# A change to a kernel

A Trainium2 kernel in raw Bass. Each change is traced through the code before it is run; then its result is given, and at the end why.

## The inputs

From the reference program:

~~~python
kernel_name = 'mk_prb_d1_jaxref_r8_114a4e'
~~~

The reference program's inputs, by name, type and shape:

~~~text
L0_attn_x: float32 [4, 512, 256]
L0_attn_wq: float32 [256, 2048]
L0_attn_w_down: float32 [256, 128]
L0_attn_w_up: float32 [128, 4096]
L0_attn_wo: float32 [2048, 256]
L0_ffn_gate_w: float32 [8, 256]
L0_ffn_w1: float32 [8, 256, 176]
L0_ffn_w2: float32 [8, 176, 256]
L0_ffn_w3: float32 [8, 256, 176]
L0_ffn_sw1: float32 [256, 176]
L0_ffn_sw2: float32 [176, 256]
L0_ffn_sw3: float32 [256, 176]
~~~

## The kernel

This version passes the check below. Parts that the changes do not touch are left out, as marked.

~~~python
from contextlib import ExitStack
import concourse.bass as bass
import numpy as np
from concourse import mybir
B, T, D = 4, 512, 256
H, DH, DL = 16, 128, 128
E, HID, TOP_K = 8, 176, 2
ROUTED_SCALE = 2.5
ROPE_BASE = 10000.0
EPS = 1e-5
SCALE = DH ** -0.5
P = 128
KD = D // P
NT = T // P
TT = B * NT
PAIRS = H // 2
HIDDEN = (E + 1) * HID
HTILES = -(-HIDDEN // P)
FPAIRS = -(-HTILES // 2)
SLOTS = H * B
# ... lines 21 to 33 stand in the diff
FCOLS = W13 + W2C
PART = [slice(0, W13), slice(W13, FCOLS)]
F32 = mybir.dt.float32
F32R = mybir.dt.float32r
BF16 = mybir.dt.bfloat16
U32 = mybir.dt.uint32
I32 = mybir.dt.int32
ALU = mybir.AluOpType
ACT = mybir.ActivationFunctionType
AX = mybir.AxisListType
# ... lines 44 to 52 left out
    return list(zip(edges, edges[1:]))
def moe_attention_kernel(nc, x_d, attn_d, ffn_d, wdown_d, gate_d, cos_d, sin_d, mask_d, ident_d,
                         iota_d, sel_d, out_d):
    with ExitStack() as ctx:
        def sb(name, shape, dt=F32):
            return ctx.enter_context(nc.sbuf_tensor(name, shape, dt))
        def ps(name, shape):
# ... lines 60 to 67 stand in the diff
        xn_lo = sb("xn_lo", [P, KD, B * T], F32R)
        ct_hi = sb("ct_hi", [P, B * T], F32R)
# ... lines 70 to 76 stand in the diff
        ident = sb("ident", [P, P])
        raw_a = sb("raw_a", [P, ATTN_COLS])
        raw_f = sb("raw_f", [P, FCOLS])
        split = sb("split", [P, W13], F32R)
        xs_hi = sb("xs_hi", [P, D], F32R)
        xs_lo = sb("xs_lo", [P, D], F32R)
        g_hi = sb("g_hi", [P, 2 * P], F32R)
# ... lines 84 to 87 left out
        m_hi = sb("m_hi", [P, 2, 2 * D], F32R)
        m_lo = sb("m_lo", [P, 2, 2 * D], F32R)
        qk_hi = sb("qk_hi", [P, 2, 2, T], F32R)
        qk_lo = sb("qk_lo", [P, 2, 2, T], F32R)
        swapped = sb("swapped", [P, 2, T])
        rot = sb("rot", [P, 2, T])
        probs = sb("probs", [P, 2, PROBS])
        pt_hi = sb("pt_hi", [P, PROBS], F32R)
        pt_lo = sb("pt_lo", [P, PROBS], F32R)
        u_hi = sb("u_hi", [P, T], F32R)
        u_lo = sb("u_lo", [P, T], F32R)
# ... lines 99 to 105 stand in the diff
        ysb = sb("ysb", [P, 2, D])
        bn = sb("bn", [P, NT, 6])
        mv = sb("mv", [P, TT, 2])
        std = sb("std", [P, TT])
        rstd = sb("rstd", [P, 3, TT])
        gate_r = sb("gate_r", [P, KD, E])
        gate = sb("gate", [P, KD, 2 * E], F32R)
        iota = sb("iota", [P, E])
        iota_e = sb("iota_e", [P, E])
        steps_r = sb("steps_r", [P, 2, E])
        steps_t = sb("steps_t", [P, 5, E])
        pick = sb("pick", [P, TOP_K, TT, E])
        best = sb("best", [P, TOP_K, TT])
        best_e = sb("best_e", [P, TT])
        topw = sb("topw", [P, TOP_K, TT])
        tsum = sb("tsum", [P, 2, TT])
        chosen = sb("chosen", [P, TT * E], BF16)
        before = sb("before", [P, P], BF16)
# ... lines 124 to 131 stand in the diff
        qk_bank = ps("qk_proj", [P, T])
        f_bank = ps("ffn", [P, T])
        out_bank = [ps(f"out_acc{i}", [P, 2, D]) for i in range(2)]
        ld_x, ld_const = [sem(f"ld_x{b}") for b in range(B)], sem("ld_const")
        ld_table, ld_a = sem("ld_table"), sem("ld_a")
        ld_raw, st_part = sem("ld_raw"), [sem(f"st_part{n}") for n in range(3)]
        ld_xs, st_y = [sem(f"ld_xs{i}") for i in range(2)], [sem(f"st_y{i}") for i in range(2)]
        ld_w13, ld_w2 = sem("ld_w13"), sem("ld_w2")
        st_zero, st_rows, ld_rows = sem("st_zero"), sem("st_rows"), [sem(f"ld_rows{g}") for g in range(GROUPS)]
        st_out = sem("st_out")
        stats, var_ok, std_ok = sem("stats"), sem("var_ok"), sem("std_ok")
        inv_step = sem("inv_step")
        xn_ok, xt_ok, xhi_ok, xlo_ok = sem("xn_ok"), sem("xt_ok"), sem("xhi_ok"), sem("xlo_ok")
        wd_hi_ok, wd_lo_ok = sem("wd_hi_ok"), sem("wd_lo_ok")
        ct_ok, cthi_ok, ctlo_ok = sem("ct_ok"), sem("cthi_ok"), sem("ctlo_ok")
        c_ok, chi_ok, clo_ok = sem("c_ok"), sem("chi_ok"), sem("clo_ok")
        logit_ok, lcopy_ok, lsum_ok, tanh_ok = sem("logit_ok"), sem("lcopy_ok"), sem("lsum_ok"), sem("tanh_ok")
# ... lines 149 to 154 stand in the diff
        sh_hi_ok, sh_lo_ok = sem("sh_hi_ok"), sem("sh_lo_ok")
        proj_ok, swap_ok = sem("proj_ok"), sem("swap_ok")
        cosm_ok, sinm_ok, rot_ok, rhi_ok, rlo_ok = ([sem(f"{n}_{x}") for x in "qk"] for n in (
            "cosm_ok", "sinm_ok", "rot_ok", "rhi_ok", "rlo_ok"))
        score_ok, max_ok, exp_ok, rsum_ok = sem("score_ok"), sem("max_ok"), sem("exp_ok"), sem("rsum_ok")
        pt_ok, pthi_ok, ptlo_ok = sem("pt_ok"), sem("pthi_ok"), sem("ptlo_ok")
        w_ok, uhi_ok, ulo_ok = sem("w_ok"), sem("uhi_ok"), sem("ulo_ok")
        d_ok, add_ok = sem("d_ok"), sem("add_ok")
        fx_ok, xshi_ok, xslo_ok = sem("fx_ok"), sem("xshi_ok"), sem("xslo_ok")
        hu_ok, th_ok, gated_ok, g_ok = sem("hu_ok"), sem("th_ok"), sem("gated_ok"), sem("g_ok")
        gt_ok, ghi_ok, glo_ok = sem("gt_ok"), sem("ghi_ok"), sem("glo_ok")
        y_ok, yev_ok, ysh_ok, yadd_ok = sem("y_ok"), sem("yev_ok"), sem("ysh_ok"), sem("yadd_ok")
        N_CONST, N_TABLE = 4, 3
# ... lines 168 to 182 stand in the diff
            return ap.bitcast(F32)
        def need(eng, semaphore, value):
            if value > 0:
                eng.wait_ge(semaphore, value)
        def flat(ap):
            return ap.rearrange("p t e -> p (t e)")
        def exists(m):
            return 0 <= m < SLOTS
        def where(m):
            return (m // 8) % 2, (m % 8) // 2, m % 2
        def prep(s):
            q, r = s // 8 + 1, s % 8
            return (q, r) if s >= 0 and q < PAIRS else (None, None)
        def ffn_tile(s):
            return s - F_AT - sum(g < s for g in GAPS) if F_AT <= s <= F_LAST and s not in GAPS else None
        def routed(f):
            return f - STILES if f is not None and f >= STILES else None
        def pro_batch(s):
            return s + LEAD + 1 if 0 <= s + LEAD + 1 < B else None
        LOGITS_AT, PICK_AT, PLACE_AT = -1, 0, 2
        RAW_DMAS = [0]
        for e in (E, *range(E)):
            RAW_DMAS.append(RAW_DMAS[-1] + 2 * len(cuts(e * HID, HID, 2 * P)))
            RAW_DMAS.append(RAW_DMAS[-1] + sum(len(cuts(e * HID + n, m, P)) for n, m in ((0, P), (P, HID - P))))
# ... lines 207 to 216 stand in the diff
        def late(m):
# ... lines 218 to 226 stand in the diff
            def expert_up(e):
                up = raw_f[:, 0:W13].rearrange("p (k w n) -> p k w n", k=KD, w=2)
                for a, z in cuts(e * HID, HID, 2 * P):
                    for w, base in enumerate((W1, W3)):
                        src = ffn_d[a // (2 * P)][:, base:base + 2 * D].rearrange("p (k n) -> p k n", k=KD)
                        at = a % (2 * P)
                        sp.dma_start(up[:, :, w, a - e * HID:z - e * HID],
                                     src[:, :, at:at + z - a]).then_inc(ld_raw, 16)
            def expert_down(e):
                for c in range(2):
                    first, rows = e * HID + c * P, min(P, HID - c * P)
                    for a, z in cuts(first, rows, P):
                        src = ffn_d[a // (2 * P)][a % P:a % P + z - a, W2 + a // P % 2 * D:W2 + a // P % 2 * D + D]
                        sp.dma_start(raw_f[a - first:z - first, W13 + c * D:W13 + c * D + D], src).then_inc(ld_raw, 16)
            for b in range(B):
                sp.dma_start(acc[:, NT * b:NT * b + NT, :],
# ... lines 243 to 248 left out
                    sp.dma_start(raw_a[:, :], attn_d[0]).then_inc(ld_a, 16)
            sp.dma_start(cos_t[:, :], cos_d).then_inc(ld_table, 16)
            sp.dma_start(sin_t[:, :], sin_d).then_inc(ld_table, 16)
            sp.dma_start(mask[:, :], mask_d).then_inc(ld_table, 16)
            sp.wait_ge(zero_ok, 3)
            expert_up(E)
            expert_down(E)
# ... lines 256 to 262 stand in the diff
                sp.wait_ge(m_ok, q)
                sp.dma_start(raw_a[:, :], attn_d[q]).then_inc(ld_a, 16)
            def expert_step(n):
                if n > 0:
                    to = ws_d[(n - 1) // 2].rearrange("p (a c) -> p a c", a=2)
                    c = PART[(n - 1) % 2]
                    sp.wait_ge(part_hi_ok, n)
# ... lines 270 to 277 left out
                        sp.wait_ge(st_part[n % 2 + 1], 16 * (n // 2))
                    (expert_up, expert_down)[n % 2](n // 2)
            def rows_in(t):
                if t >= RTILES:
                    return
                if t == 0:
# ... lines 284 to 289 stand in the diff
                if t >= RTILES:
                    return
                f = STILES + t
                if part == 0:
                    if t == 0:
                        sp.wait_ge(place_ok, 2)
                        sp.wait_ge(st_part[0], 16 * 2 * E)
                        sp.wait_ge(st_part[1], 16 * E)
                        sp.wait_ge(st_part[2], 16 * E)
                    owner_reg[0] = sp.value_load(owner[0:1, t:t + 1], min_val=0, max_val=E - 1)
                    sp.wait_ge(hu_ok, f)
                else:
                    sp.wait_ge(y_ok, f)
# ... lines 303 to 311 stand in the diff
                if s == -LEAD:
                    expert_step(0)
                for n in part_steps(s):
                    expert_step(n + 1)
                q, r = prep(s)
                if s == -1:
# ... lines 318 to 323 stand in the diff
                if f == STILES - 1:
                    rows_in(0)
                    rows_in(1)
                t = routed(f)
                if t is not None:
                    rows_in(t + 2)
# ... lines 330 to 337 stand in the diff
                sp.dma_start(out_d[b].rearrange("(i p) d -> p i d", p=P),
                             acc[:, NT * b:NT * b + NT, :]).then_inc(st_out, 16)
            sp.wait_ge(st_out, 16 * B)
        @block.tensor
        def _(pe):
            def product(out, pairs, start, stop, **kw):
# ... lines 344 to 350 left out
            def value_output(bank):
                for hp in range(2):
                    last = pe.matmul(bank[:, hp * D:hp * D + D], raw_a[:, WUV + hp * DL:WUV + hp * DL + DL],
                                     raw_a[:, WO + hp * D:WO + hp * D + D], start=True, stop=True)
                last.then_inc(m_ok, 1)
            def x_rows(b, k, bank):
                for i in range(NT):
                    pe.wait_ge(xn_ok, NT * b + i + 1)
                    last = pe.transpose(bank[:, i * P:i * P + P], xn[:, NT * b + i, k * P:k * P + P], ident[:, :])
# ... lines 360 to 372 left out
            def logits(b):
                for i in range(NT):
                    t = b * T + i * P
                    c = (NT * b + i) * 2 * E
                    for j, (a, k) in enumerate((a, k) for a in (xn_hi, xn_lo) for k in range(KD)):
# ... lines 378 to 380 left out
            def ranks():
                pe.wait_ge(chosen_ok, 1)
                pe.wait_ge(add_ok, 2)
                pe.matmul(rank_bank[:, 0:TT * E], before[:, :], chosen[:, :], start=True, stop=True)
                pe.matmul(rank_bank[:, TT * E:2 * TT * E], ones[:, :], chosen[:, :], start=True,
# ... lines 386 to 391 left out
            def project(m, which):
# ... lines 393 to 400 left out
                if which == 0:
                    if m == 0:
                        pe.wait_ge(xlo_ok, KD)
                    need(pe, swap_ok, 2 * m)
                    need(pe, cosm_ok[1], m)
# ... lines 406 to 416 left out
            def scores(m, i):
# ... lines 418 to 424 left out
                need(pe, exp_ok, 4 * m + k - 1)
# ... lines 426 to 429 left out
            def transposes(m, j):
# ... lines 431 to 436 left out
                if late(m) and (j or late(m - 1)):
                    if not late(m - 1) and j == 1:
                        pe.wait_ge(yev_ok, RTILES)
                    pe.wait_ge(ptlo_ok, 4 * m + j - 1)
                else:
                    need(pe, ptlo_ok, 4 * m + j)
# ... lines 443 to 447 left out
            def weighted(m, j):
                if not exists(m):
                    return
                if j == 0:
                    need(pe, ulo_ok, m)
                if m == 0:
                    pe.wait_ge(clo_ok, B)
                pe.wait_ge(ptlo_ok, 4 * m + j + 1)
# ... lines 456 to 460 left out
            def head_output(m, h):
# ... lines 462 to 464 left out
                if h == 0:
                    pe.wait_ge(ulo_ok, m + 1)
                    pe.wait_ge(m_lo_ok, m // 8 + 1)
                    if m % 8 == 3 and m // 8 + 1 < PAIRS:
# ... lines 469 to 474 left out
                need(pe, add_ok, NT * (m - 1) + 2 * h + 2)
                c = slice(hp * D, hp * D + D)
                for n in range(2):
                    t = slice((2 * h + n) * P, (2 * h + n + 1) * P)
                    last = product(out_bank[h][:, n, :], [((u_hi[:, t], u_lo[:, t]), (m_hi[:, par, c], m_lo[:, par, c]))],
                                   n == 0, n == 1, skip_group_check=True)
                last.then_inc(d_ok, 1)
            def bank_free(f):
                if f <= STILES:
                    need(pe, ysh_ok, f)
                else:
                    pe.wait_ge(yev_ok, f - STILES)
            def sorted_rows(f):
                t = routed(f)
                if t is None:
                    return
                bank_free(f)
                pe.wait_ge(ld_xs[t % 2], 16 * (t // 2 + 1))
                for k in range(KD):
                    last = pe.transpose(f_bank[:, k * P:k * P + P], xs[:, t % 2, k * P:k * P + P], ident[:, :])
                last.then_inc(fx_ok, 1)
            def hidden(f):
                if f is None:
                    return
                t = routed(f)
                if t is None:
# ... lines 501 to 512 left out
            def hidden_rows(f):
                if f is None:
# ... lines 515 to 519 left out
            def expert_output(f):
                if f is None:
                    return
                t = routed(f)
                pe.wait_ge(glo_ok, f + 1)
                if t is not None:
                    pe.wait_ge(ld_w2, 16 * (t + 1))
                w = [(wt[:, 0, W13 + c * D:W13 + c * D + D], wt[:, 1, W13 + c * D:W13 + c * D + D]) for c in range(2)]
                x = [(g_hi[:, c * P:c * P + P], g_lo[:, c * P:c * P + P]) for c in range(2)]
                product(f_bank[:, 0:D], list(zip(x, w)), True, True).then_inc(y_ok, 1)
            def batch_rows(s):
                b = pro_batch(s)
                if b is None:
# ... lines 533 to 536 left out
            def batch_latents(s):
                b = pro_batch(s)
                if b is None:
# ... lines 540 to 542 left out
                need(pe, ctlo_ok, b)
# ... lines 544 to 546 left out
            for s in range(-LEAD, SLOTS):
                f = ffn_tile(s)
# ... lines 549 to 561 left out
                if s > -LEAD:
# ... lines 563 to 572 left out
                if s == -LEAD:
# ... lines 574 to 581 left out
        def _(ac):
            def m_parts(p_count, parity, bank):
                ac.wait_ge(m_ok, p_count)
# ... lines 585 to 606 left out
            std_of(1, slice(NT, TT))
            def batch_latents(b):
                if b is None:
# ... lines 610 to 612 left out
            def copy_logits():
                ac.wait_ge(logit_ok, B)
                ac.activation(flat(logit), logit_bank[:, 0:TT * 2 * E], ACT.Copy).then_inc(lcopy_ok, 1)
# ... lines 616 to 623 left out
            def expert_parts(n):
                ac.wait_ge(ld_raw, 16 * RAW_DMAS[n + 1])
                need(ac, st_part[0], 16 * n)
                c = PART[n % 2]
                ac.activation(split[:, 0:c.stop - c.start], raw_f[:, c], ACT.Copy).then_inc(part_hi_ok, 1)
            def swap(m, which):
# ... lines 630 to 632 left out
                need(ac, rot_ok[which], m)
# ... lines 634 to 637 left out
            def rot_parts(m, which):
# ... lines 639 to 641 left out
                need(ac, score_ok, 4 * (m - 1))
                ac.activation(qk_hi[:, m % 2, which, :], rot[:, which, :], ACT.Copy).then_inc(rhi_ok[which], 1)
            def exps(m, i):
# ... lines 645 to 648 left out
                if k == 0:
                    need(ac, pt_ok, 4 * (m - 1))
                    need(ac, rsum_ok, m - 3)
# ... lines 652 to 663 left out
            def u_parts(m):
                if not exists(m):
                    return
                need(ac, d_ok, 2 * m)
                ac.wait_ge(w_ok, 4 * (m + 1))
                ac.activation(u_hi[:, :], u_bank[:, :], ACT.Copy).then_inc(uhi_ok, 1)
            def sorted_parts(f):
                t = routed(f)
                if t is None:
                    return
                need(ac, hu_ok, f)
                ac.wait_ge(fx_ok, t + 1)
                ac.activation(xs_hi[:, :], f_bank[:, 0:D], ACT.Copy).then_inc(xshi_ok, 1)
            def tanh(f):
                if f is None:
                    return
                need(ac, gated_ok, f)
                ac.wait_ge(hu_ok, f + 1)
                ac.activation(th[:, :], f_bank[:, 0:HID], ACT.Tanh, scale=0.5).then_inc(th_ok, 1)
            def g_parts(f):
                if f is None:
                    return
                need(ac, y_ok, f)
                ac.wait_ge(gt_ok, f + 1)
                ac.activation(g_hi[:, :], f_bank[:, 0:2 * P], ACT.Copy).then_inc(ghi_ok, 1)
            def result(f):
                t = routed(f)
                if t is None:
                    return
                need(ac, st_y[t % 2], 16 * (t // 2))
                ac.wait_ge(y_ok, f + 1)
                ac.activation(ysb[:, t % 2, :], f_bank[:, 0:D], ACT.Copy).then_inc(yev_ok, 1)
            def weights(s):
                q, r = prep(s)
                if r == 2:
                    need(ac, proj_ok, 16 * (q - 1))
                    ac.wait_ge(ld_a, 16 * (q + 1))
                    ac.activation(wa_hi[:, q % 2, :], raw_a[:, 0:WUV], ACT.Copy).then_inc(wa_hi_ok, 1)
                if r == 3:
                    need(ac, d_ok, 16 * (q - 1))
                    m_parts(q + 1, q % 2, out_bank[0][:, :, :].rearrange("p n d -> p (n d)"))
            for s in range(-LEAD, SLOTS):
                f, b, b1 = ffn_tile(s), pro_batch(s), pro_batch(s - 1)
                result(ffn_tile(s - 1))
# ... lines 708 to 719 left out
                if s > -LEAD:
# ... lines 721 to 730 left out
                if s == -LEAD:
                    shared_parts()
                    batch_latents(b1)
                if s == LOGITS_AT:
                    copy_logits()
                if b is not None:
                    x_high(b, 0, u_bank)
                    x_high(b, 1, pt_bank)
        @block.gpsimd
# ... lines 740 to 746 stand in the diff
            pool.wait_ge(ld_const, 16 * N_CONST)
            pool.tensor_scalar(iota_e[:, :], iota[:, :], 1.0, -float(E), ALU.mult, ALU.add).then_inc(const_ok, 1)
            for n in range(2):
                pool.tensor_scalar(steps_r[:, n, :], iota[:, :], float(P), float(n * E * P), ALU.mult,
                                   ALU.add).then_inc(const_ok, 1)
            for n in range(5):
                pool.tensor_scalar(steps_t[:, n, :], iota[:, :], 1.0, float(n * E), ALU.mult,
                                   ALU.add).then_inc(const_ok, 1)
# ... lines 755 to 765 left out
            def sin_product(m, which):
# ... lines 767 to 771 left out
                pool.tensor_tensor(swapped[:, which, :], swapped[:, which, :], sin_t[:, :],
                                   ALU.mult).then_inc(sinm_ok[which], 1)
            def rotate(m, which):
# ... lines 775 to 778 left out
                pool.tensor_tensor(rot[:, which, :], rot[:, which, :], swapped[:, which, :],
                                   ALU.add).then_inc(rot_ok[which], 1)
            def rot_parts(m, which):
                if not exists(m):
                    return
                pool.wait_ge(rhi_ok[which], m + 1)
                pool.tensor_tensor(qk_lo[:, m % 2, which, :], rot[:, which, :], f32(qk_hi[:, m % 2, which, :]),
                                   ALU.subtract).then_inc(rlo_ok[which], 1)
            def scatter(n):
                k, t = divmod(n, TT)
# ... lines 789 to 808 stand in the diff
                rotate(s + 3, 1)
                rot_parts(s + 3, 0)
                rot_parts(s + 3, 1)
                sin_product(s + 4, 0)
                if s == -LEAD:
                    shared_parts()
                if r == 2:
# ... lines 816 to 823 stand in the diff
        def _(ve):
            steps = {"route": 0, "inv": 0, "adds": 0, "shared": 0, "back": 0}
            def step(ins):
                steps["route"] += 1
                ins.then_inc(route_step, 1)
                ve.wait_ge(route_step, steps["route"])
            def variance(b):
                ve.wait_ge(ld_x[b], 16)
                need(ve, inv_step, b)
                for i in range(NT):
                    last = ve.bn_stats(bn[:, i, :], acc[:, NT * b + i, :])
                last.then_inc(stats, 1)
                ve.wait_ge(stats, b + 1)
                for i in range(NT):
                    last = ve.bn_aggr(mv[:, NT * b + i, :], bn[:, i, :])
                last.then_inc(inv_step, 1)
            def guarded(n, t, b):
                ve.wait_ge(inv_step, b)
                ve.tensor_scalar(rstd[:, 0, t], mv[:, t, 1], EPS, None, ALU.add).then_inc(var_ok, 1)
            def inverse_std(n, t):
                v, r, m = (rstd[:, k, t] for k in range(3))
                ve.wait_ge(std_ok, n + 1)
                step(ve.reciprocal(r, std[:, t]))
                step(ve.tensor_tensor(m, v, r, ALU.mult))
                step(ve.tensor_tensor(m, m, r, ALU.mult))
                step(ve.tensor_scalar(m, m, -0.5, 1.5, ALU.mult, ALU.add))
# ... lines 850 to 856 stand in the diff
                ve.tensor_tensor(xn_lo[:, k, b * T:b * T + T], bank[:, :],
                                 f32(xn_hi[:, k, b * T:b * T + T]), ALU.subtract).then_inc(xlo_ok, 1)
            def latent_low(b, bank):
                ve.wait_ge(cthi_ok, b + 1)
                ve.tensor_tensor(ct_lo[:, b * T:b * T + T], bank,
                                 f32(ct_hi[:, b * T:b * T + T]), ALU.subtract).then_inc(ctlo_ok, 1)
# ... lines 863 to 883 left out
            guarded(1, slice(NT, TT), B)
            m_parts(1, 0, f_bank[:, :])
            inverse_std(1, slice(NT, TT))
            normalised(1)
            def batch_latents(b):
                if b is None:
                    return
# ... lines 891 to 896 stand in the diff
            all_t = [P, TT, E]
            numbers = iota_e[:, :].unsqueeze(1).to_broadcast(all_t)
            def route_scores():
                ve.wait_ge(tanh_ok, 1)
                ve.wait_ge(const_ok, 3 + 1 + 2 + 5)
                step(ve.tensor_scalar(score[:, :, :], score[:, :, :], 0.5, 0.5, ALU.mult, ALU.add))
            def route_best(k):
                of = (score, work)[k]
                step(ve.tensor_reduce(best[:, k, :], of[:, :, :], AX.X, ALU.max))
                step(ve.tensor_tensor(pick[:, k, :, :], of[:, :, :],
                                      best[:, k, :].unsqueeze(2).to_broadcast(all_t), ALU.is_equal))
                step(ve.tensor_tensor(pick[:, k, :, :], pick[:, k, :, :], numbers, ALU.mult))
            def route_pick(k):
                step(ve.tensor_reduce(best_e[:, :], pick[:, k, :, :], AX.X, ALU.min))
                step(ve.tensor_tensor(pick[:, k, :, :], numbers, best_e[:, :].unsqueeze(2).to_broadcast(all_t),
                                      ALU.is_equal))
                if k == 0:
                    step(ve.scalar_tensor_tensor(out=work[:, :, :], in0=pick[:, 0, :, :], scalar=-4.0,
                                                 in1=score[:, :, :], op0=ALU.mult, op1=ALU.add))
                else:
                    ve.tensor_tensor(chosen[:, :].rearrange("p (t e) -> p t e", e=E), pick[:, 0, :, :],
                                     pick[:, 1, :, :], ALU.add).then_inc(chosen_ok, 1)
            def route_weights():
                step(ve.tensor_tensor(tsum[:, 0, :], best[:, 0, :], best[:, 1, :], ALU.add))
                step(ve.tensor_scalar(tsum[:, 0, :], tsum[:, 0, :], 1e-20, None, ALU.add))
                step(ve.reciprocal(tsum[:, 1, :], tsum[:, 0, :]))
                for k in range(TOP_K):
                    last = ve.scalar_tensor_tensor(out=topw[:, k, :], in0=best[:, k, :], scalar=0.5 * ROUTED_SCALE,
                                                   in1=tsum[:, 1, :], op0=ALU.mult, op1=ALU.mult)
                step(last)
            def copy_ranks():
                ve.wait_ge(rank_ok, 1)
                ve.tensor_copy(ranks_of, rank_bank[:, 0:2 * TT * E]).then_inc(rcopy_ok, 1)
            rank = ranks_of[:, 0:TT * E].rearrange("p (t e) -> p t e", e=E)
            count = ranks_of[:, TT * E:].rearrange("p (t e) -> p t e", e=E)
            ends = tiles_of[:, 1, E:2 * E]
            def place_counts():
                ve.wait_ge(rcopy_ok, 1)
                step(ve.tensor_copy(scan[:, 0, TT + 1:2 * TT, :], count[:, 0:TT - 1, :]))
                for n, d in enumerate((1, 2, 4, 8)):
                    step(ve.tensor_tensor(scan[:, (n + 1) % 2, TT:2 * TT, :], scan[:, n % 2, TT:2 * TT, :],
                                          scan[:, n % 2, TT - d:2 * TT - d, :], ALU.add))
            def place_tiles():
                step(ve.tensor_tensor(best_e[:, 0:E], scan[:, 0, 2 * TT - 1, :], count[:, TT - 1, :], ALU.add))
                ve.tensor_tensor(score[:, :, :], scan[:, 0, TT:2 * TT, :], rank, ALU.add)
                step(ve.tensor_tensor(work[:, :, :], best_e[:, 0:E].unsqueeze(1).to_broadcast(all_t),
                                      flat(steps_r[:, :, :]).unsqueeze(2).to_broadcast(all_t), ALU.is_gt))
                step(ve.tensor_reduce(tiles_of[:, 0, E:2 * E], work[:, :, :].rearrange("p t e -> p e t"), AX.X, ALU.add))
            def place_starts():
                for to, of, d in ((1, 0, 1), (2, 1, 2), (1, 2, 4)):
                    step(ve.tensor_tensor(tiles_of[:, to, E:2 * E], tiles_of[:, of, E:2 * E],
                                          tiles_of[:, of, E - d:2 * E - d], ALU.add))
                step(ve.tensor_tensor(tiles_of[:, 2, E:2 * E], ends, tiles_of[:, 0, E:2 * E], ALU.subtract))
                step(ve.scalar_tensor_tensor(out=work[:, :, :],
                                             in0=tiles_of[:, 2, E:2 * E].unsqueeze(1).to_broadcast(all_t),
                                             scalar=float(P), in1=score[:, :, :], op0=ALU.mult, op1=ALU.add))
            def place_rows():
                for k in range(TOP_K):
                    last = ve.tensor_tensor(pick[:, k, :, :], pick[:, k, :, :], work[:, :, :], ALU.mult)
                step(last)
                for k in range(TOP_K):
                    last = ve.tensor_reduce(tsum[:, k, :], pick[:, k, :, :], AX.X, ALU.add)
                step(last)
                ve.tensor_copy(place[:, :, :], tsum[:, :, :]).then_inc(place_ok, 1)
            def place_owners():
# ... lines 962 to 969 stand in the diff
                ve.wait_ge(swap_ok, 2 * m + which + 1)
                need(ve, rlo_ok[which], m)
                ve.tensor_tensor(rot[:, which, :], qk_bank[:, :], cos_t[:, :], ALU.mult).then_inc(cosm_ok[which], 1)
            def rotate(m, which):
                if not exists(m):
                    return
                ve.wait_ge(cosm_ok[which], m + 1)
                ve.wait_ge(sinm_ok[which], m + 1)
                ve.tensor_tensor(rot[:, which, :], rot[:, which, :], swapped[:, which, :],
                                 ALU.add).then_inc(rot_ok[which], 1)
            def row_max(m, i):
# ... lines 981 to 985 left out
                ve.tensor_tensor_reduce(a, a, mask[:, T - n:T], -SCALE, 3e38, ALU.add, ALU.min,
# ... lines 987 to 992 left out
            def pt_parts(m, j):
# ... lines 994 to 998 left out
                ve.tensor_tensor(pt_lo[:, c], turn_bank(m, j)[:, 0:n], f32(pt_hi[:, c]), ALU.subtract).then_inc(ptlo_ok, 1)
            def u_parts(m):
                if not exists(m):
                    return
                if m == 0:
                    ve.wait_ge(st_zero, 16 * 3)
                ve.wait_ge(uhi_ok, m + 1)
                ve.tensor_tensor(u_lo[:, :], u_bank[:, :], f32(u_hi[:, :]), ALU.subtract).then_inc(ulo_ok, 1)
            def add_head(m, h):
# ... lines 1008 to 1012 left out
                need(ve, add_ok, steps["adds"] - 2)
                need(ve, ysh_ok, steps["shared"])
                need(ve, yadd_ok, steps["back"])
                for n in range(2):
                    i = 2 * h + n
                    a = acc[:, NT * b + i, :]
                    ve.scalar_tensor_tensor(out=a, in0=out_bank[h][:, n, :], scalar=rsum[:, m % 4, i:i + 1], in1=a,
                                            op0=ALU.mult, op1=ALU.add).then_inc(add_ok, 1)
# ... lines 1021 to 1026 left out
            def sorted_parts(f):
                t = routed(f)
                if t is None:
                    return
                ve.wait_ge(xshi_ok, t + 1)
                ve.tensor_tensor(xs_lo[:, :], f_bank[:, 0:D], f32(xs_hi[:, :]), ALU.subtract).then_inc(xslo_ok, 1)
            def gate_h(f):
                if f is None:
                    return
                ve.wait_ge(th_ok, f + 1)
                need(ve, g_ok, f)
                ve.scalar_tensor_tensor(out=gated[:, :], in0=th[:, :], scalar=1.0, in1=f_bank[:, 0:HID],
                                        op0=ALU.add, op1=ALU.mult).then_inc(gated_ok, 1)
            def gate_up(f):
                if f is None:
                    return
                ve.wait_ge(gated_ok, f + 1)
                need(ve, gt_ok, f)
                ve.tensor_tensor(g[:, 0:HID], gated[:, :], f_bank[:, HID:UP], ALU.mult).then_inc(g_ok, 1)
            def g_parts(f):
                if f is None:
# ... lines 1048 to 1050 left out
            def add_shared(f):
                if f is None or routed(f) is not None:
                    return
                ve.wait_ge(y_ok, f + 1)
                need(ve, add_ok, steps["adds"])
                a = acc[:, f, :]
                ve.scalar_tensor_tensor(out=a, in0=f_bank[:, 0:D], scalar=0.5, in1=a, op0=ALU.mult,
                                        op1=ALU.add).then_inc(ysh_ok, 1)
                steps["shared"] += 1
            def add_routed(g):
                ve.wait_ge(ld_rows[g], 16 * PER_GROUP)
                need(ve, add_ok, steps["adds"])
# ... lines 1063 to 1069 stand in the diff
                                                op0=ALU.mult, op1=ALU.add).then_inc(yadd_ok, 1)
                steps["back"] += PER_GROUP
            def add_group(s, at):
                if (s, at) in ADDS:
                    add_routed(ADDS[s, at])
            for s in range(-LEAD, SLOTS + 1):
                f, b, b1 = ffn_tile(s), pro_batch(s), pro_batch(s - 1)
# ... lines 1077 to 1079 left out
                add_shared(ffn_tile(s - 1))
# ... lines 1081 to 1092 left out
                if s == PLACE_AT:
                    place_counts()
                    place_tiles()
                if s == PLACE_AT + 1:
                    place_starts()
                    place_rows()
                if s == PLACE_AT + 2:
# ... lines 1100 to 1109 left out
                if s > -LEAD:
# ... lines 1111 to 1115 left out
                if s == PICK_AT + 1:
                    copy_ranks()
                invert_sums(s + 1)
                row_max(s + 2, 1)
                g_parts(f)
                pt_parts(s + 1, 1)
                add_head(s, 0)
# ... lines 1123 to 1128 stand in the diff
                    x_low(b, 0, u_bank)
                    x_low(b, 1, pt_bank)
                    if b + 1 < B:
                        normalised(b + 1)
                add_group(s, END)
def _pairs_of_heads(wq, w_up, wo):
    halves = np.concatenate([np.arange(0, DH, 2), np.arange(1, DH, 2)])
    blob = np.zeros((PAIRS, P, ATTN_COLS), wq.dtype)
    q = wq.reshape(KD, P, PAIRS, 2, DH)[..., halves]
    blob[:, :, WQ:WK] = q.transpose(2, 1, 0, 3, 4).reshape(PAIRS, P, -1)
    kv = w_up.reshape(DL, PAIRS, 2, 2, DH)
    blob[:, :, WK:WUV] = kv[:, :, :, 0, :][..., halves].transpose(1, 0, 2, 3).reshape(PAIRS, P, -1)
    blob[:, :, WUV:WO] = kv[:, :, :, 1, :].transpose(1, 3, 2, 0).reshape(PAIRS, P, -1)
    blob[:, :, WO:] = wo.reshape(PAIRS, 2, DH, D).transpose(0, 2, 1, 3).reshape(PAIRS, P, -1)
    return blob
def _pairs_of_hidden(w1, w3, w2, sw1, sw3, sw2):
    n = FPAIRS * 2 * P
    up = np.zeros((2, D, n), w1.dtype)
    down = np.zeros((n, D), w1.dtype)
    for e in range(E + 1):
        at = slice(e * HID, (e + 1) * HID)
        up[0, :, at], up[1, :, at], down[at] = (w1[e], w3[e], w2[e]) if e < E else (sw1, sw3, sw2)
    blob = np.zeros((FPAIRS, P, FFN_COLS), w1.dtype)
    u = up.reshape(2, KD, P, FPAIRS, 2 * P).transpose(3, 2, 0, 1, 4)
    blob[:, :, W1:W2] = u.reshape(FPAIRS, P, -1)
    blob[:, :, W2:] = down.reshape(FPAIRS, 2, P, D).transpose(0, 2, 1, 3).reshape(FPAIRS, P, -1)
    return blob
def _constants():
# ... lines 1157 to 1160 left out
    mask = np.zeros((P, T), np.float32)
    mask[:, T - P:] = np.where(np.arange(P)[:, None] >= np.arange(P)[None, :], 0.0, -BIG)
    iota = np.tile(np.arange(E, dtype=np.float32), (P, 1))
    owner = np.arange(FPAIRS * 2 * P) // HID
    chosen = (owner[None, :] == np.arange(E + 1)[:, None])
# ... lines 1166 to 1168 left out
    return {"cos": cos, "sin": sin, "mask": mask, "ident": np.eye(P, dtype=np.float32),
            "iota": iota, "sel": np.ascontiguousarray(sel)}
def kernel(**inputs):
    import concourse.bacc as _bacc
    from concourse.bass_utils import run_bass_kernel_spmd as _run
    a = {name: np.asarray(value) for name, value in inputs.items()}
# ... lines 1175 to 1184 left out
    aps = {name: nc.dram_tensor(f"in_{name}", v.shape, mybir.dt.from_np(v.dtype), kind="ExternalInput").ap()
           for name, v in ins.items()}
    out = nc.dram_tensor("out", (B, T, D), F32, kind="ExternalOutput").ap()
    moe_attention_kernel(nc, aps["x"], aps["attn"], aps["ffn"], aps["wdown"], aps["gate"], aps["cos"],
                         aps["sin"], aps["mask"], aps["ident"], aps["iota"], aps["sel"], out)
    r = _run(nc, [{f"in_{name}": v for name, v in ins.items()}], core_ids=[0])
    return r.results[0]["out"]
~~~

## The check

Each version is built for the chip and then run in the instruction-level simulator with its race detector on. The run must end, and the outputs must be finite and agree with the reference within bounds. A version can fail by a data race, a semaphore race, a deadlock, NaN or inf, wrong values, a read of memory that it has not written, or a refusal by the build. The simulator fills memory that was never written with NaN and refuses most reads of bytes that still belong to an earlier tile.

## Change 1, to the kernel above

~~~diff
--- before.py
+++ after.py
@@ -21,13 +21,14 @@
 LEAD = 4
 CPARTS = 3
 BIG = 1e30
+DX = D + 1
 GROUPS = TT // 2
 PER_GROUP = 2 * TOP_K
 RTILES = (TOP_K * B * T + E * (P - 1)) // P
 STILES = TT
 FTILES = STILES + RTILES
 F_AT = -3
-GAPS = (STILES - 3,)
+GAPS = (STILES - 3, STILES - 2)
 F_LAST = F_AT + FTILES - 1 + len(GAPS)
 UP = 2 * HID
 W13, W2C = KD * UP, 2 * D
@@ -60,8 +61,8 @@
             return ctx.enter_context(nc.psum_tensor(name, shape, F32))
         def sem(name):
             return ctx.enter_context(nc.semaphore(name))
-        xs_d = nc.dram_tensor("xs_sorted", (RTILES * P, D), F32).ap()
-        ys_d = nc.dram_tensor("ys_sorted", (RTILES * P, D), F32).ap()
+        xs_d = nc.dram_tensor("xs_sorted", (RTILES * P, DX), F32).ap()
+        ys_d = nc.dram_tensor("ys_tokens", (1 + TOP_K * TT * P, D), F32).ap()
         ws_d = nc.dram_tensor("expert_parts", (E, P, 2 * FCOLS), F32).ap()
         acc = sb("acc", [P, TT, D])
         xn_hi = sb("xn_hi", [P, KD, B * T], F32R)
@@ -70,7 +71,7 @@
         ct_lo = sb("ct_lo", [P, B * T], F32R)
         c_hi = sb("c_hi", [P, TT, DL], F32R)
         c_lo = sb("c_lo", [P, TT, DL], F32R)
-        xn = sb("xn", [P, TT, D])
+        xn = sb("xn", [P, TT, DX])
         cos_t = sb("cos_t", [P, T])
         sin_t = sb("sin_t", [P, T])
         mask = sb("mask", [P, T])
@@ -99,7 +100,7 @@
         nbias = sb("nbias", [P, 2, NT])
         sums = sb("sums", [P, 4, NT])
         rsum = sb("rsum", [P, 4, NT])
-        xs = sb("xs", [P, 2, D])
+        xs = sb("xs", [P, 2, DX])
         th = sb("th", [P, HID])
         gated = sb("gated", [P, HID])
         g = sb("g", [P, 2 * P])
@@ -124,8 +125,9 @@
         ones = sb("ones", [P, P], BF16)
         tiles_of = sb("tiles_of", [P, 3, 2 * E])
         place = sb("place", [P, TOP_K, TT], I32)
-        owner_f = sb("owner_f", [P, 40])
         owner = sb("owner", [P, 40], I32)
+        first_id = sb("first_id", [P, 1])
+        home = sb("home", [P, 2], I32)
         s_bank = [ps(f"scores{i}", [P, T]) for i in range(2)]
         pt_bank = ps("probs_t", [P, T])
         u_bank = ps("u_acc", [P, T])
@@ -149,6 +151,7 @@
         route_step, chosen_ok, rank_ok, rcopy_ok, place_ok = (sem("route_step"), sem("chosen_ok"), sem("rank_ok"),
                                                               sem("rcopy_ok"), sem("place_ok"))
         const_ok, zero_ok = sem("const_ok"), sem("zero_ok")
+        ids_ok, ids2_ok, home_ok = sem("ids_ok"), sem("ids2_ok"), sem("home_ok")
         wa_hi_ok, wa_lo_ok = sem("wa_hi_ok"), sem("wa_lo_ok")
         m_ok, m_hi_ok, m_lo_ok = sem("m_ok"), sem("m_hi_ok"), sem("m_lo_ok")
         part_hi_ok, part_lo_ok = sem("part_hi_ok"), sem("part_lo_ok")
@@ -168,15 +171,16 @@
         wd_hi = m_hi[:, 1, 0:D].rearrange("p (k n) -> p k n", k=KD)
         wd_lo = m_lo[:, 1, 0:D].rearrange("p (k n) -> p k n", k=KD)
         wd_r = probs[:, 1, 0:D].rearrange("p (k n) -> p k n", k=KD)
-        scan = xs[:, :, :].rearrange("p a d -> p (a d)").rearrange("p (a t e) -> p a t e", a=2, e=E)
+        scan = xs[:, :, :].rearrange("p a d -> p (a d)")[:, 0:2 * 2 * TT * E].rearrange("p (a t e) -> p a t e", a=2, e=E)
         route_m = ysb[:, :, :].rearrange("p a d -> p (a d)")
         logit = route_m[:, 0:2 * TT * E].rearrange("p (t e) -> p t e", t=TT)
         score, work = (route_m[:, n * TT * E:(n + 1) * TT * E].rearrange("p (t e) -> p t e", t=TT) for n in (2, 3))
         ranks_of = route_m[:, 0:2 * TT * E]
         latent_bank = rank_bank = out_bank[0][:, :, :].rearrange("p n d -> p (n d)")
         logit_bank = out_bank[1][:, :, :].rearrange("p n d -> p (n d)")
-        zeros = u_lo[:, 0:D].bitcast(F32)
+        zeros = u_lo[:, 0:DX].bitcast(F32)
         route_t = route_m[:, 0:40 * E].rearrange("p (t e) -> p t e", e=E)
+        owner_f = route_m[:, 40 * E:40 * E + 40]
         back = [raw_f[:, n * D:n * D + D] for n in range(4)] + [raw_a[:, n * D:n * D + D] for n in range(6)] + [
             wt[:, n // 4, n % 4 * D:n % 4 * D + D].bitcast(F32) for n in range(6)]
         def f32(ap):
@@ -207,10 +211,11 @@
         RAW_DMAS = RAW_DMAS[2:]
         def part_steps(s):
             return (s + 3,) if 0 <= s + 3 < 2 * E else ()
+        SCATTERS = {at: 3 for at in range(PLACE_AT + 1, PLACE_AT + 11)} | {PLACE_AT + 11: 2}
         def scatter_steps(s):
-            n = 4 * (s - PLACE_AT - 1)
-            return range(n, n + 4) if 0 <= n < TOP_K * TT else ()
-        GATHERS = {54: 2, 55: 2, 56: 2, 57: 2, 58: 2, 59: 2, 60: 2, 61: 7, 62: 7, 63: 4}
+            n = sum(m for at, m in SCATTERS.items() if at < s)
+            return range(n, n + SCATTERS.get(s, 0))
+        BACK = {F_LAST + 3: (0, 1), F_LAST + 4: (2, 3), F_LAST + 5: (4, 5), F_LAST + 6: (6, 7)}
         EARLY, MIDDLE, END = range(3)
         ADDS = {(61, EARLY): 0, (61, MIDDLE): 1, (61, END): 2, (62, EARLY): 3, (62, MIDDLE): 4, (62, END): 5,
                 (63, MIDDLE): 6, (63, END): 7}
@@ -218,9 +223,8 @@
             return m > F_LAST + 1
         def turn_bank(m, j):
             return f_bank if late(m) and j % 2 else pt_bank
-        def gather_steps(s):
-            n = sum(m for at, m in GATHERS.items() if at < s)
-            return range(n, n + GATHERS.get(s, 0))
+        def back_steps(s):
+            return BACK.get(s, ())
         block = ctx.enter_context(nc.Block())
         @block.sync
         def _(sp):
@@ -256,7 +260,7 @@
             def zero_rows(n):
                 third = RTILES // 3
                 sp.dma_start(xs_d.rearrange("(t p) d -> p t d", p=P)[:, n * third:(n + 1) * third, :],
-                             zeros.unsqueeze(1).to_broadcast([P, third, D])).then_inc(st_zero, 16)
+                             zeros.unsqueeze(1).to_broadcast([P, third, DX])).then_inc(st_zero, 16)
             def attn_weights(q):
                 sp.wait_ge(wa_hi_ok, q)
                 sp.wait_ge(wa_lo_ok, q)
@@ -284,6 +288,7 @@
                     sp.wait_ge(st_rows, 16 * TOP_K * TT)
                 if t >= 2:
                     sp.wait_ge(fx_ok, t - 1)
+                    sp.wait_ge(home_ok, t - 1)
                 sp.dma_start(xs[:, t % 2, :], xs_d[t * P:(t + 1) * P, :]).then_inc(ld_xs[t % 2], 16)
             owner_reg = [None]
             def weights_in(t, part):
@@ -303,9 +308,17 @@
                 src = ws_d[bass.ds(owner_reg[0], 1)].rearrange("o p (a c) -> p (o a) c", a=2)
                 c = slice(0, W13) if part == 0 else slice(W13, FCOLS)
                 sp.dma_start(f32(wt[:, :, c]), src[:, :, c]).then_inc((ld_w13, ld_w2)[part], 16)
-            def result_out(t):
-                sp.wait_ge(yev_ok, t + 1)
-                sp.dma_start(ys_d[t * P:(t + 1) * P, :], ysb[:, t % 2, :]).then_inc(st_y[t % 2], 16)
+            def results_in(g):
+                if g == 0:
+                    for i in range(2):
+                        sp.wait_ge(st_y[i], 16 * len(range(i, RTILES, 2)))
+                    sp.wait_ge(m_ok, PAIRS)
+                    sp.wait_ge(y_ok, FTILES)
+                rows = [ys_d[1 + k * TT * P:][2 * g * P:2 * (g + 1) * P].rearrange("(i p) d -> i p d", p=P)
+                        for k in range(TOP_K)]
+                for i in range(2):
+                    sp.dma_start(xn[:, 2 * g + i, 0:D], rows[0][i]).then_inc(ld_rows[g], 16)
+                    sp.dma_start(back[2 * g + i], rows[1][i]).then_inc(ld_rows[g], 16)
             for s in range(-LEAD, SLOTS):
                 if s in (-4, -3, -2):
                     zero_rows(s + 4)
@@ -318,6 +331,9 @@
                     attn_weights(1)
                 if r == 5 and q + 1 < PAIRS:
                     attn_weights(q + 1)
+                for g in back_steps(s):
+                    sp.wait_ge(ulo_ok, s)
+                    results_in(g)
                 f = ffn_tile(s)
                 if f is None:
                     continue
@@ -330,8 +346,6 @@
                 if f >= STILES - 1:
                     weights_in(f + 1 - STILES, 0)
                     weights_in(f + 1 - STILES, 1)
-                if t is not None:
-                    result_out(t)
             for b in range(B):
                 sp.wait_ge(add_ok, NT * (SLOTS - 8 + 2 * b + 2))
                 sp.wait_ge(yadd_ok, (b + 1) * NT * TOP_K)
@@ -740,7 +754,7 @@
         def _(pool):
             pool.memset(raw_f[:, W13 + D:FCOLS], 0.0).then_inc(zero_ok, 1)
             pool.memset(g[:, :], 0.0).then_inc(zero_ok, 1)
-            pool.memset(u_lo[:, 0:D].bitcast(U32), 0).then_inc(zero_ok, 1)
+            pool.memset(u_lo[:, 0:DX].bitcast(U32), 0).then_inc(zero_ok, 1)
             pool.memset(scan[:, :, 0:TT + 1, :], 0.0).then_inc(const_ok, 1)
             pool.memset(tiles_of[:, :, 0:E], 0.0).then_inc(const_ok, 1)
             pool.memset(ones[:, :], 1.0).then_inc(const_ok, 1)
@@ -789,20 +803,30 @@
                 if n == 0:
                     pool.wait_ge(place_ok, 1)
                     pool.wait_ge(st_zero, 16 * 3)
+                    pool.wait_ge(ids_ok, 1)
+                if n == TT:
+                    pool.wait_ge(st_rows, 16 * TT)
+                    pool.tensor_scalar(xn[:, :, D:DX], xn[:, :, D:DX], 1.0, float(TT * P), ALU.mult,
+                                       ALU.add).then_inc(ids2_ok, 1)
+                    pool.wait_ge(ids2_ok, 1)
                 pool.indirect_dma_start(out=xs_d, out_offset=bass.IndirectOffsetOnAxis(ap=place[:, k, t:t + 1], axis=0),
                                         in_=xn[:, t, :], in_offset=None).then_inc(st_rows, 16)
-            def gather(n, head, j):
-                t, k = divmod(n, TOP_K)
-                if n == 0:
-                    for i in range(2):
-                        pool.wait_ge(st_y[i], 16 * len(range(i, RTILES, 2)))
-                    pool.wait_ge(m_ok, PAIRS)
-                    pool.wait_ge(y_ok, FTILES)
-                if head > SLOTS - LEAD:
-                    pool.wait_ge(ptlo_ok, 4 * head + 1 + 4 * j // GATHERS[head])
-                pool.indirect_dma_start(out=xn[:, t, :] if k == 0 else back[t], out_offset=None, in_=ys_d,
-                                        in_offset=bass.IndirectOffsetOnAxis(ap=place[:, k, t:t + 1], axis=0)
-                                        ).then_inc(ld_rows[n // PER_GROUP], 16)
+            def result_home(f):
+                t = routed(f)
+                if t is None:
+                    return
+                pool.wait_ge(home_ok, t + 1)
+                pool.wait_ge(yev_ok, t + 1)
+                pool.indirect_dma_start(out=ys_d,
+                                        out_offset=bass.IndirectOffsetOnAxis(ap=home[:, t % 2:t % 2 + 1], axis=0),
+                                        in_=ysb[:, t % 2, :], in_offset=None).then_inc(st_y[t % 2], 16)
+            def row_homes(f):
+                t = routed(f)
+                if t is None:
+                    return
+                pool.wait_ge(ld_xs[t % 2], 16 * (t // 2 + 1))
+                need(pool, st_y[t % 2], 16 * (t // 2))
+                pool.tensor_copy(home[:, t % 2:t % 2 + 1], xs[:, t % 2, D:DX]).then_inc(home_ok, 1)
             for s in range(-LEAD, SLOTS):
                 q, r = prep(s)
                 sin_product(s + 3, 1)
@@ -816,8 +840,8 @@
                     weights_low(q)
                 for n in scatter_steps(s):
                     scatter(n)
-                for j, n in enumerate(gather_steps(s)):
-                    gather(n, s, j)
+                result_home(ffn_tile(s - 1))
+                row_homes(ffn_tile(s))
                 if s == -LEAD + 1:
                     pool.tensor_scalar(before[:, :], mask[:, T - P:T], -1.0, None, ALU.is_lt).then_inc(const_ok, 1)
         @block.vector
@@ -850,7 +874,7 @@
                 step(ve.tensor_tensor(v, m, r, ALU.mult))
             def normalised(b):
                 for t in range(NT * b, NT * b + NT):
-                    ve.tensor_scalar(xn[:, t, :], acc[:, t, :], mv[:, t, 0:1],
+                    ve.tensor_scalar(xn[:, t, 0:D], acc[:, t, :], mv[:, t, 0:1],
                                      rstd[:, 0, t:t + 1], ALU.subtract, ALU.mult).then_inc(xn_ok, 1)
             def x_low(b, k, bank):
                 ve.wait_ge(xhi_ok, KD * b + k + 1)
@@ -891,6 +915,13 @@
                 latent_low(b, latent_bank)
                 latent_rows(b, u_bank)
             ve.wait_ge(ld_table, 16 * N_TABLE)
+            def row_ids():
+                below = route_m[:, 0:P]
+                ve.wait_ge(const_ok, 3 + 1 + 2 + 5)
+                step(ve.tensor_scalar(below, mask[:, T - P:T], -1.0, None, ALU.is_ge))
+                step(ve.tensor_reduce(first_id[:, :], below, AX.X, ALU.add))
+                ve.tensor_scalar(xn[:, :, D], steps_r[:, :, :].rearrange("p n e -> p (n e)"), first_id[:, 0:1],
+                                 None, ALU.add).then_inc(ids_ok, 1)
             def route_sums():
                 ve.wait_ge(lcopy_ok, 1)
                 ve.tensor_tensor(score[:, :, :], logit[:, :, 0:E], logit[:, :, E:2 * E], ALU.add).then_inc(lsum_ok, 1)
@@ -962,8 +993,8 @@
                 all_o = [P, 40, E]
                 step(ve.tensor_tensor(route_t, flat(steps_t[:, :, :]).unsqueeze(2).to_broadcast(all_o),
                                       ends.unsqueeze(1).to_broadcast(all_o), ALU.is_ge))
-                step(ve.tensor_reduce(owner_f[:, :], route_t, AX.X, ALU.add))
-                ve.tensor_scalar(owner[:, :], owner_f[:, :], float(E - 1), None, ALU.min).then_inc(place_ok, 1)
+                step(ve.tensor_reduce(owner_f, route_t, AX.X, ALU.add))
+                ve.tensor_scalar(owner[:, :], owner_f, float(E - 1), None, ALU.min).then_inc(place_ok, 1)
             def cos_product(m, which):
                 if not exists(m):
                     return
@@ -1063,7 +1094,7 @@
                 for k in range(TOP_K):
                     for i in range(2):
                         t = 2 * g + i
-                        of = xn[:, t, :] if k == 0 else back[t]
+                        of = xn[:, t, 0:D] if k == 0 else back[t]
                         if k == 1:
                             ve.wait_ge(yadd_ok, steps["back"] + i + 1)
                         ve.scalar_tensor_tensor(out=acc[:, t, :], in0=of, scalar=topw[:, k, t:t + 1], in1=acc[:, t, :],
@@ -1123,6 +1154,8 @@
                 cos_product(s + 4, 0)
                 if s == -LEAD:
                     batch_latents(b1)
+                if s == LOGITS_AT - 1:
+                    row_ids()
                 if s == LOGITS_AT:
                     route_sums()
                 if b is not None:
~~~

### Trace

1. Hunks in order.
 - `DX = D + 1` = 257; `GAPS` becomes (13, 14).
 - `xs_d` becomes 4992 x 257; `ys_d` becomes (1 + 4096) x 256.
 - `xn` and `xs` gain a column; `owner_f` moves into `route_m`; `first_id`, `home` are new.
 - Semaphores `ids_ok`, `ids2_ok`, `home_ok` are new.
 - The `scan` view is now a slice of `xs`, and the `zeros` view is resized.
 - `SCATTERS` and `BACK` replace the 4-per-step scatter and the `GATHERS`.
 - SP: `zero_rows` is wider, `rows_in` waits on `home_ok`, `results_in` replaces `result_out`.
 - Pool: `ids2_ok` update at n == TT; `result_home` and `row_homes` replace `gather`.
 - Vector: `row_ids` is new; `normalised`, `place_owners`, `add_routed` use new slices.

2. Space. `xn` grows 16·4 = 64 B to 16448; `xs` grows 8 B; `first_id` 4 and `home` 8 are added; `owner_f` gives back 160. The net change is -76 B before padding. Three semaphores join the set.

3. Views. `scan` takes 2·2·16·8 = 512 of 514 elements, contiguous. `owner_f` takes columns 320 to 359 of 512, behind `route_t` (0 to 319). It overlaps `score` (256 to 383), whose last read is in `place_starts`, earlier on Vector and followed by `step` waits.

4. Schedule. `ffn_tile`: s=12 gives 15; s=13 and 14 are gaps; s=15 gives 18-2 = 16; last f = 54 at `F_LAST` = -3+55-1+2 = 53. Scatters: 3 at each of s=3..12 (30), then 2 at s=13, total 32 = TOP_K·TT. SP at s=12 enters `rows_in(0)` and waits `st_rows` 512, which pool fills at its s=13. Could pool's s=13 need something SP issues later? `attn_weights(3)` at s=13 serves m=24 onward, and tile 0's weights serve f=16 at s=15. No printed cycle appears.

5. Ids. `below` = mask ≥ -1 is 1 where column ≤ partition, so `first_id` = p+1. `steps_r` flattened is 128·t for t = 0..15 (iota·128 + n·1024). The id is 1+128t+p, from 1 to 2048, and adding 2048 gives 2049 to 4096, exact in fp32. `results_in` reads `ys_d[1 + k * TT * P:]` from 2gP: for g=0, k=1, i=1 the rows are 2177 to 2304, token tile 1 of choice 1. This matches.

6. `row_ids` neighbours. At s=-2 it writes `route_m[:, 0:P]`; `copy_logits` on ScalarE writes the same bytes after `logit_ok` B. Is Vector's read of `below` before that? Both statements on `below` are `step`-waited, then Vector runs `x_low(3, ...)` at the same s, raising `xlo_ok`. The last logits use `xn_lo` of batch 3; the exact PE wait is in omitted lines, but the data dependence leads through that increment. The constants wait is 11, the value before `before` adds the twelfth, and Pool alone increments it. `ld_table` was waited, so `mask` is loaded.

7. Column D. `normalised` writes 0:D; PE transposes read k·P to k·P+P, at most column 255. The strided write touches only column 256, disjoint in bytes. `scatter(0)` waits `ids_ok` 1. At n=16 pool waits `st_rows` 256, when exactly 16 DMAs have been issued, so the value means full completion of each. The update is then closed by `pool.wait_ge(ids2_ok, 1)` before the next DMA reads the column.

8. Zeros. The memset covers `u_lo[:, 0:DX]`, `zero_ok` 3 gates the SP DMAs, `u_parts(0)` waits `st_zero` 48, and so does `scatter(0)`. Three thirds of 13 tiles cover 39. Padding rows hold id 0.

9. Homes and `xs`, t=0, 1, 2, 38. `row_homes(0)` at s=15 waits `ld_xs[0]` 16, copies fp32 to int32, `home_ok` 1. `rows_in(2)` waits `fx_ok` 1 and `home_ok` 1, so both readers of slot 0 have finished before overwrite and before `ld_xs[0]` moves to 32. `result_home(0)` at s=16 waits `home_ok` 1 and `yev_ok` 1. `row_homes(2)` waits `st_y[0]` 16, so the slot-0 offsets have been consumed. ScalarE's `result(2)` waits the same before rewriting `ysb[0]`. For t=38, `result_home` runs at s=54, inside the loop. Cycle check: `row_homes(t)` sits behind `yev_ok` t, whose weights SP issued at the step of t-2, while SP's new wait at step t wants `home_ok` t+1. It advances.

10. Row 0 of `ys_d`. Every padding row scatters there. The Trainium skill's DMA page says indices repeated in one indirect scatter leave one writer's data; `results_in` begins at row 1, so row 0 is never read. Are scatters t-1 and t ordered? `result_home(t)` waits only `home_ok` and `yev_ok`, and `row_homes(t)` waits `st_y[t%2]`, the count for t-2. So scatter t-1 may be in flight, and two padded tiles, such as unused tail tiles, both write row 0. This is a real unordered write pair, but with dead data. The passing scatters to `xs_d` also overlap in flight, though on distinct rows; a detector taking the whole tensor would already reject those. A detector resolving real rows could flag this pair. It stays open as a risk without effect on values.

11. Return path. `results_in(0)` at s=56 waits `st_y` 16·20 and 16·19, all 39 scatters. All rows 1 to 4096 are then written, one per scattered token choice. `ld_rows[g]` gets 4 DMAs = 64 = 16·PER_GROUP. `y_ok` FTILES frees `wt`; `m_ok` PAIRS covers PE's reads of `raw_a`. The removed gathers stood on pool's queue: is pool's last read of `raw_a` in `weights_low(7)` (s=50) ordered before SP's write? PE needs the low weights for m=56 projections, issued ahead of PE's weighted work at s=55, and SP waits `ulo_ok` 56. That wait also replaces `ptlo_ok`, which paced the gathers. `raw_f`'s parts ended in `st_part` waits SP already made. `xn` readers ended at `st_rows` 512, waited in `rows_in(0)`.

12. Late bank use. `late(m)` is m > 54, and m=55, j=1 waits `yev_ok` 39, reached by ScalarE's result at s=54. Adds start at s=61, after loads at 56 to 59, with no SP dependence on the adds before its final loop.

13. Weighing. No certain fault appears: ids, counts, slot reuse and the return path all agree. The riskiest new access is the pair of row-0 scatters, which no wait orders; only `ys_d[1 + k * TT * P:]` makes it harmless. The riskiest closed access is the reload of `xs`, closed by `sp.wait_ge(home_ok, t - 1)`. The forecast is a pass, with a reported data race on row 0 as the main alternative.

Verdict before the run: it passes the check (chance of passing: 73 in 100).

### Result

The version failed with a data race.

~~~text
RaceCondition: Single-core race (core 0)
WRITE(ys_tokens) without proper synchronization with prior op WRITE(ys_tokens) that updates st_y1 to 288, but this WRITE only waited on st_y1 >= 272. Both are SDMA packets (numbered per (queue, engine) ring, over the whole run, in the order their producers registered them): prior is packets on SWDGE queue 0 (qPoolDynamic) engines 8,9,10,11,12,13,14,15 (#67 on engine 0); current is packets on SWDGE queue 0 (qPoolDynamic) engines 0,1,2,3,4,5,6,7,8,9,10,11,12,13,14,15 (#68 on engine 0): the two DMAs spray these bytes over their engines differently (or the simulator does not know which engine move [cut]
Prior Instruction I-12179 :  PL DMACopy out=[dt.float32@ys_tokens_set:[[256, 4097], [1, 256]]] in=[dt.float32@ysb_set+256:[[512, 128], [1, 256]], dt.int32@home_set+1:[[2, 128], [1, 1]], R[Pool_last_index_12177]] queue=qPoolDynamic mode=Copy oob_is_err=True cce_op=AluOpType.bypass single_packet=False ant_dge_precooked=False  update:S[st_y1]+=16
Current Instruction I-12199 :  PL DMACopy out=[dt.float32@ys_tokens_set:[[256, 4097], [1, 256]]] in=[dt.float32@ysb_set:[[512, 128], [1, 256]], dt.int32@home_set:[[2, 128], [1, 1]], R[Pool_last_index_12197]] queue=qPoolDynamic mode=Copy oob_is_err=True cce_op=AluOpType.bypass single_packet=False ant_dge_precooked=False  update:S[st_y0]+=16
~~~

## Trying a fix

Step 10 found this fault. The prior write, taking `st_y1` to 288, is tile 35's scatter; the current one is tile 36's, behind only `row_homes(35)`'s wait for 272. Both hit row 0. `result_home` must wait for the preceding tile's full count; duplicates remain harmless there.

~~~diff
--- before.py
+++ after.py
@@ -818,4 +818,5 @@
                 pool.wait_ge(home_ok, t + 1)
                 pool.wait_ge(yev_ok, t + 1)
+                need(pool, st_y[(t + 1) % 2], 16 * ((t + 1) // 2) if t > 0 else 0)
                 pool.indirect_dma_start(out=ys_d,
                                         out_offset=bass.IndirectOffsetOnAxis(ap=home[:, t % 2:t % 2 + 1], axis=0),
~~~

For t = 36 the new wait is `st_y[1]` at 288, exactly the missing count; for t = 1 it is `st_y[0]` at 16, and t = 0 waits for nothing. Each wait needs only a scatter already issued on Pool, so it adds no cycle, and later increments come after it. No space is added. The remaining risk is a hidden fault in the return path, such as the reuse of `raw_a`, whose ordering rests partly on left-out lines. Chance of passing: 84 in 100.

The patched version passed the check.

The pass confirms that waiting for the preceding scatter's full count closes the reported race; the patched version was not run on a chip. The patch cures the fault and gives up any overlap between neighbouring result scatters, including pairs without a shared row. The `if t > 0 else 0` changes nothing, since the count is already 0 at t = 0 and `need` then skips the wait. The waits and counts that close this race are all printed; the ordering of the `raw_a` reuse still rests partly on left-out lines, and for it there is only the pass.

## Why change 1 failed

The rule comes from the message: two overlapping writes need a wait, even when both stand on one queue. The Trainium skill's DMA page agrees that one queue does not order them. Before the change, `result_out` wrote each tile to its own rows, `ys_d[t * P:(t + 1) * P, :]`, so neighbouring writes never overlapped. After it, every padding row carries id 0, so two neighbouring tiles that both hold padding write row 0 of `ys_d`.

The trace in hindsight. Step 10 found the exact place, called it "a real unordered write pair" and then set it aside as "dead data". Step 13 rested the pass on `ys_d[1 + k * TT * P:]`. That line protects values, while the check fails a version on a data race whether or not the bytes are read later.

Step 10 left open whether the detector resolves rows. The comparison it made there already pointed to the answer: the `xs_d` scatters overlap in flight in the passing kernel on distinct rows, so a detector that resolves rows accepts them and would see the shared row 0.

Whether two neighbouring tiles are both padded was also workable. 4096 routed rows fill 32 tiles when there is no padding, against `RTILES` = 39, so unused tiles at the tail are likely for ordinary routing. Steps 5, 9 and 11, on the ids, the slot reuse and the return path, hold.

To carry over. When padding rows of an indirect scatter are sent to one dump row, check that each scatter that may write that row is ordered after the full count of every earlier scatter that may write it, or that scatters in flight together use different dump rows. Alternating semaphores with a t-2 wait leave neighbours unordered. That the dump row is never read saves the values but not the race check.
